# A change to a kernel

A Trainium2 kernel in raw Bass. Each change is traced through the code before it is run; then its result is given, and at the end why.

## The inputs

The reference program's inputs, by name, type and shape:

~~~text
x: float32 [2, 2048, 512]
ctx_2048: float32 [2, 128, 1024]
mask_S_fk1: float32 [2048]
mask_S_fk0: float32 [2048]
L0_xattn_Wq: float32 [512, 1024]
L0_xattn_Wk: float32 [1024, 1024]
L0_xattn_Wv: float32 [1024, 1024]
L0_xattn_Wo: float32 [1024, 512]
L0_xattn_bo: float32 [512]
L0_xattn_token_indices_A: int32 [2]
L0_xattn_token_indices_B: int32 [2]
L1_xattn_Wq: float32 [512, 1024]
L1_xattn_Wk: float32 [1024, 1024]
L1_xattn_Wv: float32 [1024, 1024]
L1_xattn_Wo: float32 [1024, 512]
L1_xattn_bo: float32 [512]
L1_xattn_token_indices_A: int32 [2]
L1_xattn_token_indices_B: int32 [2]
~~~

## The kernel

This version passes the check below. Parts that the changes do not touch are left out, as marked.

~~~python
from contextlib import ExitStack
import concourse.bass as bass
from concourse import mybir
F32 = mybir.dt.float32
F32R = mybir.dt.float32r
I32 = mybir.dt.int32
ALU = mybir.AluOpType
ACT = mybir.ActivationFunctionType
AX_X = mybir.AxisListType.X
P = 128
LAYERS = 2
SUPPRESS = 20.0
def two_cross_attentions(nc, xT, ctxT, masks, Wk, Wv, Wq, Wo, bo, idx, yT):
    C, ROWS = xT.shape
    CT, BT = ctxT.shape
    HW = masks.shape[1]
    INNER = Wk.shape[2]
    B = ROWS // HW
    T = BT // B
    NI = idx.shape[1] // (2 * LAYERS)
    D = 64
    H = INNER // D
    PAIRS = H // 2
    Q = 512
    NCH = ROWS // Q
    CPB = HW // Q
    TOTAL = LAYERS * NCH
    XT = C // P
    KTL = CT // P
    NB = Q // P
    SCALE = float(D) ** -0.5
    SUP = 64
    MRW = 96
# ... lines 34 to 41 stand in the diff
    with ExitStack() as ctx:
        def sb(name, shape, dt):
            return ctx.enter_context(nc.sbuf_tensor(name, shape, dt))
        def sem(name):
            return ctx.enter_context(nc.semaphore(name))
        wq_hi = sb("wq_hi", [P, PAIRS, XT, P], F32R)
        wq_lo = sb("wq_lo", [P, PAIRS, XT, P], F32R)
        wo_hi = sb("wo_hi", [P, 2, XT, 4, P], F32R)
        wo_lo = sb("wo_lo", [P, 2, XT, 4, P], F32R)
        km = sb("km", [P, H, T], F32R)
        kt = sb("kt", [P, H, T], F32R)
        v = sb("v", [P, INNER], F32)
        x_f = sb("x_f", [P, XT, Q], F32)
        x_hi = sb("x_hi", [P, XT, Q], F32R)
        x_lo = sb("x_lo", [P, XT, Q], F32R)
# ... lines 57 to 62 left out
        res = sb("res", [P, XT, Q], F32)
        w_st = sb("w_st", [P, 2, 4, P], F32)
        rec = sb("rec", [P, Q], F32)
        rec_hi = sb("rec_hi", [P, Q], F32R)
        rec_lo = sb("rec_lo", [P, Q], F32R)
        sup_c = sb("sup_c", [P, Q], F32R)
        mneg = sb("mneg", [P, 2, NB, 32], F32)
        ident = sb("ident", [P, P], F32)
        rsel = sb("rsel", [P, 4, P], F32R)
# ... lines 72 to 79 stand in the diff
        s_lo = [o_lo[:, 2 * i:2 * i + 2, :].rearrange("p a b -> p (a b)") for i in range(4)]
        k_hi = qt[:, :, :, :].rearrange("p a b n -> p (a b n)")
        k_lo = qe[:, :, :, :].rearrange("p a b n -> p (a b n)")
        v_s = probs[:, 0:2, :, :].rearrange("p b n c -> p b (n c)")
        tok = rec
        ind = probs[:, 2, :, :].rearrange("p a n -> p (a n)")
        ind_a, ind_b, ind_n = (ind[:, i * T:(i + 1) * T] for i in range(3))
        idx_f = ind[:, 3 * T:3 * T + 2 * LAYERS * NI]
        idx_w = ind[:, 3 * T + 32:3 * T + 32 + 2 * LAYERS * NI]
        row_s = ind[:, 3 * T + 64:3 * T + 128]
        ints = probs[:, 3, 0, :].bitcast(I32)
        ext = sup_c[:, :].rearrange("p (l a t) -> p l a t", l=LAYERS, a=2)
        MR = 2 * HW // P
        m_f, m_hi, m_lo = w_st[0:MR, 0, 0, :], rec_hi[0:MR, 0:P], rec_lo[0:MR, 0:P]
        banks = [ctx.enter_context(nc.psum_tensor(f"bank{i}", [P, 512], F32)) for i in range(8)]
        q_ps, bc_ps, out_ps = banks[0], banks[2], banks[3]
# ... lines 96 to 103 stand in the diff
        w_used = sem("w_used")
        k_hi_done = sem("k_hi_done")
        k_lo_done = sem("k_lo_done")
        k_out = sem("k_out")
        v_done = sem("v_done")
        v_out = sem("v_out")
        consts = sem("consts")
        pool_c = sem("pool_c")
        small_in = sem("small_in")
        sup_out = sem("sup_out")
        ext_out = sem("ext_out")
        x_in = sem("x_in")
        x_hi_done = sem("x_hi_done")
        x_lo_done = sem("x_lo_done")
        sup_in = sem("sup_in")
        km_in = [sem(f"km_in{i}") for i in range(2)]
        kt_in = [sem(f"kt_in{i}") for i in range(2)]
        v_in = [sem(f"v_in{i}") for i in range(2)]
        q_done = sem("q_done")
# ... lines 123 to 142 left out
        out_done = sem("out_done")
        res_done = sem("res_done")
        r_in = [sem(f"r_in{i}") for i in range(XT)]
        y_out = [sem(f"y_out{i}") for i in range(XT)]
        sl_in = [[sem(f"{w}_sl_in{i}") for i in range(2)] for w in ("wq", "wo")]
        sl_hi = [sem("wq_sl_hi"), sem("wo_sl_hi")]
        sl_lo = [sem("wq_sl_lo"), sem("wo_sl_lo")]
# ... lines 150 to 157 stand in the diff
        def need(eng, s, count):
            if not isinstance(count, int) or count > 0:
                eng.wait_ge(s, count)
        def pair(g, s, off):
            i = s + off
            dg, i = i // PAIRS, i % PAIRS
            c = g + dg
            if isinstance(c, int) and not 0 <= c < TOTAL:
                return None
            return c * PAIRS + i, c, i
        def chunks(eng, step):
            for s in (6, 7):
                step(-1, s, 0)
            for layer in range(LAYERS):
                g0 = layer * NCH
                alone = range(2) if layer == 0 else range(g0, g0 + 1)
                for g in alone:
                    for s in range(PAIRS):
                        step(g, s, layer)
                with eng.Fori(alone[-1] + 1, g0 + NCH - 1) as g:
                    for s in range(PAIRS):
                        step(g, s, layer)
                for s in range(PAIRS):
                    step(g0 + NCH - 1, s, layer)
            for s in range(PAIRS):
                step(TOTAL, s, LAYERS - 1)
        def layer_of(g, layer):
# ... lines 185 to 228 stand in the diff
                need(sp, x_lo_done, XT * c)
                src = xT if layer == 0 else x1_d
                if layer:
                    for t in range(XT):
                        sp.wait_ge(y_out[t], 16 * (c - NCH + 1))
                col = (c - layer * NCH) * Q
                sp.dma_start(x_f[:, :, :], src[:, bass.ds(col, Q)].rearrange("(t p) n -> p t n", p=P)).then_inc(x_in, 16)
            def load_sup(c):
# ... lines 237 to 254 stand in the diff
                cs = slice(half * 512, (half + 1) * 512)
                sp.dma_start(v[:, cs], v_d[lb, :, cs]).then_inc(v_in[half], 16)
            def load_res(c, t, layer):
# ... lines 258 to 276 stand in the diff
                here = inside or 0 <= g < TOTAL
                before = inside or g >= 1
                if here and nxt:
                    if s == 0:
                        load_x(g + 1, layer_of(g + 1, layer))
# ... lines 282 to 310 stand in the diff
                    dst = yT if lc == LAYERS - 1 else x1_d
                    sp.wait_ge(res_done, PAIRS * c + s + 1)
                    sp.dma_start(dst[t * P:(t + 1) * P, bass.ds((c - lc * NCH + 1) * Q - Q, Q)], res[:, t, :]).then_inc(y_out[t], 16)
            chunks(sp, step)
            for t in range(XT):
# ... lines 316 to 326 stand in the diff
                            pe.wait_ge(k_lo_done, 4 * l)
                        for m in range(PAIRS):
                            for i, (wt, cx) in enumerate(parts):
                                mm = pe.matmul(banks[m // 2][:, (m % 2) * BT:(m % 2 + 1) * BT],
                                               wt[:, m * P:(m + 1) * P], cx[:, kk, :],
                                               start=(kk == 0 and i == 0 and m % 2 == 0),
                                               stop=(kk == KTL - 1 and i == 2), skip_group_check=True)
                    else:
                        if w == KTL and l:
                            pe.wait_ge(v_done, 4 * l)
                        for b in range(B):
                            for nh in range(2):
                                for i, (wt, cx) in enumerate(parts):
                                    mm = pe.matmul(banks[4 + 2 * b + nh][:, :], cx[:, kk, b * T:(b + 1) * T],
                                                   wt[:, nh * 512:(nh + 1) * 512],
# ... lines 342 to 354 stand in the diff
                    pe.wait_ge(mrow_done, 2 * k + h + 1)
                    need(pe, p_done, 2 * k + h - 1)
                    hd = 2 * i + h
                    pe.matmul(lg_ps[h][:, :], km[:, hd, :], qe[:, i % 2, h, :], start=True, stop=False)
                    pe.matmul(lg_ps[h][:, :], kt[:, hd, :], qt[:, i % 2, h, :], start=False, stop=True)\
                      .then_inc(lg_done, 1)
            def spread(k, c, i):
                if i % 4 == 0:
                    pe.wait_ge(rec_done, 2 * c + i // 4 + 1)
                need(pe, on_done, k)
                pe.matmul(bc_ps[:, :], rsel[:, i % 4, :], rec_hi[:, :], start=True, stop=False)
# ... lines 366 to 375 stand in the diff
                for n in range(NB):
                    mm = pe.matmul(mx_ps[h][:, n * T:(n + 1) * T], qe[:, i % 2, h, n * P:(n + 1) * P],
                                   km[:, 2 * i + h, :], start=True, stop=True)
# ... lines 379 to 384 left out
            def probs_v(k, c, i):
# ... lines 386 to 388 left out
                need(pe, oun_done, k)
                for h in range(2):
                    hd = 2 * i + h
                    mm = pe.matmul(pv_ps[h * D:(h + 1) * D, :], v[:, hd * D:(hd + 1) * D], probs[:, i % 4, h, :],
                                   start=True, stop=True)
                mm.then_inc(pv_done, 1)
            def denominators(k, c, i):
                rnd = (i // 2) % 2
                if rnd == 0:
                    need(pe, rec_raw, 2 * c + i // 4)
# ... lines 399 to 402 left out
            def project_q(k, c, i):
                if i == 0:
                    pe.wait_ge(x_hi_done, XT * (c + 1))
                if isinstance(c, int) and c == NCH:
                    pe.wait_ge(sl_lo[0], i + 1)
                need(pe, qhi_done, 2 * k)
                need(pe, qlo_done, 2 * k)
                n = 0
                for wt, xx in ((wq_hi, x_hi), (wq_lo, x_hi), (wq_hi, x_lo)):
                    if i == 0 and xx is x_lo:
                        pe.wait_ge(x_lo_done, XT * (c + 1))
                    for t in range(XT):
                        mm = pe.matmul(q_ps[:, :], wt[:, i, t, :], xx[:, t, :], start=(n == 0), stop=(n == 3 * XT - 1))
                        n += 1
# ... lines 417 to 424 stand in the diff
                        pe.wait_ge(o_done, PAIRS * c + 4 * hf + kk + 1)
                    for n, (wt, oo) in enumerate(((wo_hi, o_hi), (wo_lo, o_hi), (wo_hi, o_lo))):
                        mm = pe.matmul(out_ps[:, :], wt[:, hf, t, kk, :], oo[:, 4 * hf + kk, :],
                                       start=(kk == 0 and n == 0), stop=(kk == 3 and n == 2))
                mm.then_inc(out_done, 1)
            def step(g, s, layer):
                now, ahead, far = pair(g, s, 0), pair(g, s, 1), pair(g, s, AHEAD)
                last, norm, unit = pair(g, s, -1), pair(g, s, -NORM), pair(g, s, -PAIRS)
# ... lines 433 to 444 left out
                if unit:
                    project_out(*unit, layer_of(unit[1], layer))
                if ahead:
                    turn_maxima(*ahead)
                if far:
                    project_q(*far)
# ... lines 451 to 500 stand in the diff
                    nc.scalar.activation(probs[:, i % 4, h, :], lg_ps[h][:, :], ACT.Exp).then_inc(p_done, 1)
            def q_dup(k, c, i):
                act.wait_ge(qhi_done, 2 * k + 2)
                nc.scalar.copy(qt[0:D, i % 2, :, :], qe[0:D, i % 2, :, :]).then_inc(qdup_done, 1)
            def copy_o(k, c, i):
                act.wait_ge(pv_done, k + 1)
                need(act, o_done, k - 3)
                nc.scalar.copy(o_f[:, i % 4, :], pv_ps[:, :]).then_inc(oun_done, 1)
            def max_rows(k, c, i):
# ... lines 510 to 525 stand in the diff
                    q_hi(*ahead)
                if now:
                    exps(*now)
                if ahead:
                    q_dup(*ahead)
                if s == 6 and (not isinstance(g, int) or 0 <= g < TOTAL - 1):
                    split_x(g + 1)
                if ahead:
                    max_rows(*ahead)
                if last:
# ... lines 536 to 544 stand in the diff
            chain = [0]
            def link(ins):
# ... lines 547 to 569 stand in the diff
                    link(nc.vector.scalar_tensor_tensor(out=dst, in0=row_s[:, 0:1], scalar=float(hi), in1=dst,
                                                        op0=ALU.is_lt, op1=ALU.mult))
                for n, lo in enumerate((SUP, SUP + 2)):
                    is_row(row_s[:, 1 + n:2 + n], lo, lo + 2)
                for h in range(2):
                    is_row(row_s[:, 3 + h:4 + h], MRW + h, MRW + h + 1)
                for n in range(4):
                    for h in range(2):
                        r = 32 * (2 * (n % 2) + h) + n // 2
                        c0 = 5 + 2 * n + h
# ... lines 580 to 626 stand in the diff
                for h in range(2):
                    dve.wait_ge(qhi_done, 2 * k + h + 1)
                    need(dve, lg_done, 2 * k + h - 3)
                    nc.vector.tensor_tensor(qt[D:P, i % 2, h, :], q_ps[h * D:(h + 1) * D, :], qe[0:D, i % 2, h, :],
                                            ALU.subtract).then_inc(qlo_done, 1)
            def row_max(k, c, i, h):
                dve.wait_ge(mx_done, 2 * k + h + 1)
                if h == 0:
                    need(dve, mt_done, k - 1)
                nc.vector.tensor_reduce(mneg[:, i % 2, :, h], mx_ps[h][:, :].rearrange("p (n t) -> p n t", t=T), AX_X,
                                        ALU.max, negate=True).then_inc(mred_done, 1)
            def normalise(k, c, i):
                dve.wait_ge(bc_done, k + 1)
                dve.wait_ge(oun_done, k + 1)
                nc.vector.tensor_tensor(o_f[:, i % 4, :], o_f[:, i % 4, :], bc_ps[:, :], ALU.mult).then_inc(on_done, 1)
            def split_o(k, c, i):
                need(dve, out_done, PAIRS * c + 4 * (i // 4) - 4)
# ... lines 644 to 646 left out
                nc.vector.tensor_tensor(o_lo[:, i, :], o_f[:, i % 4, :], o_hi[:, i, :], ALU.subtract).then_inc(o_done, 1)
            def reciprocals(k, c, i):
# ... lines 649 to 651 left out
                need(dve, bc_done, 4 * n)
# ... lines 653 to 655 left out
                nc.vector.tensor_tensor(rec_lo[:, :], rec[:, :], rec_hi[:, :], ALU.subtract).then_inc(rec_done, 1)
            def add_out(k, c, i, lc):
                hf, t = i // 4, i % 4
                dve.wait_ge(out_done, k + 1)
                if hf == 0:
                    dve.wait_ge(r_in[t], 16 * (c + 1))
                    ins = nc.vector.scalar_tensor_tensor(out=res[:, t, :], in0=out_ps[:, :], scalar=bo_s[:, lc, t:t + 1],
                                                         in1=res[:, t, :], op0=ALU.add, op1=ALU.add)
                else:
# ... lines 665 to 678 stand in the diff
                    q_lo(*ahead)
                    row_max(*ahead, 0)
                if norm and s % 4 == 0:
# ... lines 682 to 685 left out
                if s == 6 and (not isinstance(g, int) or 0 <= g < TOTAL - 1):
                    split_x(g + 1)
# ... lines 688 to 690 left out
                if last and last[2] % 4 == 3:
                    reciprocals(*last)
                if unit:
# ... lines 694 to 702 stand in the diff
            nc.gpsimd.iota(ints[:, 64:64 + T], pattern=[[1, T]], base=0, channel_multiplier=0).then_inc(pool_c, 1)
            nc.gpsimd.iota(ints[:, 32:33], pattern=[[0, 1]], base=0, channel_multiplier=1).then_inc(pool_c, 1)
            nc.gpsimd.memset(mneg[:, :, :, :], 0.0).then_inc(pool_c, 1)
            for r in range(2):
                nc.gpsimd.memset(ssel[:, r, 0:1], 1.0 - r).then_inc(pool_c, 1)
                nc.gpsimd.memset(ssel[:, r, 1:2], float(r)).then_inc(pool_c, 1)
# ... lines 709 to 719 stand in the diff
            pool.wait_ge(k_out, 16 * K_STORES * LAYERS)
            def rows(k, c, i):
                need(pool, lg_done, 2 * k - 2)
                if i == 0:
                    pool.wait_ge(sup_in, 16 * (c + 1))
                for h in range(2):
                    src = sup_c[SUP:P, :].bitcast(F32)
                    nc.gpsimd.tensor_tensor(qe[SUP:P, i % 2, h, :], src, src, ALU.add).then_inc(mz_done, 1)
            def step(g, s, layer):
                far = pair(g, s, AHEAD)
                if far:
                    rows(*far)
            chunks(pool, step)
def kernel(**inputs):
# ... lines 734 to 739 left out
    arrays = {
        "xT": np.ascontiguousarray(a["x"].reshape(Bn * HWn, Cn).T),
        "ctxT": np.ascontiguousarray(a["ctx_2048"].reshape(-1, a["ctx_2048"].shape[-1]).T),
        "masks": np.stack([a["mask_S_fk1"], a["mask_S_fk0"]]),
        "Wk": np.stack([a[l + "Wk"] for l in lay]),
        "Wv": np.stack([a[l + "Wv"] for l in lay]),
        "Wq": np.stack([a[l + "Wq"] for l in lay]),
        "Wo": np.stack([a[l + "Wo"] for l in lay]),
        "bo": np.ascontiguousarray(np.stack([a[l + "bo"] for l in lay]).reshape(-1, P).T),
        "idx": np.concatenate([a[l + "token_indices_" + s] for l in lay for s in "AB"])[None, :],
    }
    nc = bacc.Bacc("TRN2", target_bir_lowering=False, num_devices=1)
    args = [nc.dram_tensor(n, x.shape, mybir.dt.from_np(x.dtype), kind="ExternalInput").ap() for n, x in arrays.items()]
    yT = nc.dram_tensor("yT", (Cn, Bn * HWn), F32, kind="ExternalOutput").ap()
# ... lines 754 to 756 left out
~~~

## The check

Each version is built for the chip and then run in the instruction-level simulator with its race detector on. The run must end, and the outputs must be finite and agree with the reference within bounds. A version can fail by a data race, a semaphore race, a deadlock, NaN or inf, wrong values, a read of memory that it has not written, or a refusal by the build. The simulator fills memory that was never written with NaN and refuses most reads of bytes that still belong to an earlier tile.

## Change 1, to the kernel above

~~~diff
--- before.py
+++ after.py
@@ -34,8 +34,9 @@
     AHEAD = 2
     NORM = 5
     assert T == P and PAIRS == 8 and XT == 4 and NB == 4 and NCH == 8 and B == 2
-    km_d = nc.dram_tensor("km_d", (LAYERS * B, P, H * T), F32, kind="Internal").ap()
-    kt_d = nc.dram_tensor("kt_d", (LAYERS * B, P, H * T), F32, kind="Internal").ap()
+    kh_d = nc.dram_tensor("kh_d", (LAYERS * B, P, PAIRS * T), F32, kind="Internal").ap()
+    kl_d = nc.dram_tensor("kl_d", (LAYERS * B, P, PAIRS * T), F32, kind="Internal").ap()
+    ext_d = nc.dram_tensor("ext_d", (LAYERS, P - SUP, H * T), F32, kind="Internal").ap()
     v_d = nc.dram_tensor("v_d", (LAYERS * B, T, INNER), F32, kind="Internal").ap()
     sup_d = nc.dram_tensor("sup_d", (4, HW), F32, kind="Internal").ap()
     x1_d = nc.dram_tensor("x1_d", (C, ROWS), F32, kind="Internal").ap()
@@ -72,8 +73,8 @@
         ssel = sb("ssel", [P, 2, 32], F32)
         bo_s = sb("bo_s", [P, LAYERS, XT], F32)
         c_f = x_f[:, :, :].rearrange("p a (b n) -> p (a b) n", n=BT)
-        c_hi = x_hi[:, :, :].rearrange("p a (b n) -> p (a b) n", n=BT)
-        c_lo = x_lo[:, :, :].rearrange("p a (b n) -> p (a b) n", n=BT)
+        c_hi = wo_hi[:, 0, :, :, :].rearrange("p a b n -> p (a b n)").rearrange("p (k n) -> p k n", n=BT)
+        c_lo = wo_lo[:, 0, :, :, :].rearrange("p a b n -> p (a b n)").rearrange("p (k n) -> p k n", n=BT)
         stage = [res[:, 0:2, :], res[:, 2:4, :], o_f[:, 0:2, :], o_f[:, 2:4, :]]
         stage = [s.rearrange("p a b -> p (a b)") for s in stage]
         s_hi = [o_hi[:, 2 * i:2 * i + 2, :].rearrange("p a b -> p (a b)") for i in range(4)]
@@ -96,8 +97,9 @@
         lg_ps = [banks[4], banks[5]]
         mx_ps = [banks[1], lg_ps[1]]
         pv_ps, sum_ps = banks[6], banks[7]
-        c_in = sem("c_in")
-        c_split = sem("c_split")
+        c_in = [sem(f"c_in{i}") for i in range(4)]
+        c_hi_done = sem("c_hi_done")
+        c_lo_done = sem("c_lo_done")
         w_in = [sem(f"w_in{i}") for i in range(4)]
         w_hi_done = sem("w_hi_done")
         w_lo_done = sem("w_lo_done")
@@ -150,8 +152,12 @@
         block = ctx.enter_context(nc.Block())
         W_TILES = 2 * KTL
         KV = LAYERS * W_TILES
-        K_STORES = 3 * 2 * B
-        EXTRA = 8
+        K_STORES = 2 * B
+        TILES = [(0, w) for w in range(W_TILES)]
+        for w in range(W_TILES):
+            TILES.append((1, w))
+            if w % 4 == 3:
+                TILES.append((None, w // 4))
         BIAS_STEPS = 4
         DVE_CONSTS = BIAS_STEPS + 5 + 8 + 24 + LAYERS * (2 * (1 + 2 * NI) + 2 + 4)
         POOL_CONSTS = 10
@@ -185,44 +191,17 @@
             return g // NCH if isinstance(g, int) else layer
         @block.sync
         def _(sp):
-            sp.dma_start(c_f, ctxT.rearrange("(k p) n -> p k n", p=P)).then_inc(c_in, 16)
-            def w_load(w, l):
-                need(sp, w_lo_done, l * W_TILES + w - 3)
+            def w_load(n):
+                need(sp, w_lo_done, n - 3)
+                l, w = TILES[n]
                 kk = w % KTL
-                src = (Wk if w < KTL else Wv)[l, kk * P:(kk + 1) * P, :]
-                sp.dma_start(stage[w % 4], src).then_inc(w_in[w % 4], 16)
-            def layer_loads(l, first):
-                for w in range(W_TILES):
-                    w_load(w, l)
-                    if w == 1 and first:
-                        sp.dma_start(m_f, masks.rearrange("a (r n) -> (a r) n", n=P)).then_inc(small_in, 16)
-                        sp.dma_start(ints[:, 0:2 * LAYERS * NI],
-                                     idx.partition_broadcast(P)).then_inc(small_in, 16)
-                        sp.dma_start(bo_s[:, :, :], bo.rearrange("p (l t) -> p l t", t=XT)).then_inc(small_in, 16)
-                    if w == W_TILES - 4:
-                        need(sp, k_hi_done, 4 * (l + 1))
-                        need(sp, k_lo_done, 4 * (l + 1))
-                        for part, dst, row in ((k_hi, km_d, 0), (k_lo, kt_d, 0), (k_hi, kt_d, D)):
-                            src = part.bitcast(F32).rearrange("p (m b t) -> p m b t", m=PAIRS, b=B)
-                            for b in range(B):
-                                rows = dst[l * B + b, row:row + D, :].rearrange("d (m h t) -> d m h t", h=2, t=T)
-                                for h in range(2):
-                                    sp.dma_start(rows[:, :, h, :], src[h * D:(h + 1) * D, :, b, :]).then_inc(k_out, 16)
-            layer_loads(0, True)
-            layer_loads(1, False)
-            for j in range(8):
-                need(sp, w_lo_done, KV + j - 3)
-                if j < 4:
-                    src, dst = Wq[0, j * P:(j + 1) * P, :], stage[j % 4]
-                else:
-                    src = Wo[0, (j - 4) * 2 * P:(j - 3) * 2 * P, :].rearrange("(a p) n -> p a n", p=P)
-                    dst = stage[j % 4].rearrange("p (a n) -> p a n", a=2)
-                sp.dma_start(dst, src).then_inc(w_in[j % 4], 16)
-            sp.wait_ge(consts, BIAS_STEPS)
-            for i, part in enumerate((m_hi, m_lo)):
-                for a in range(2):
-                    sp.dma_start(sup_d[2 * a + i, :].rearrange("(r n) -> r n", n=P),
-                                 part[a * MR // 2:(a + 1) * MR // 2, :].bitcast(F32)).then_inc(sup_out, 16)
+                src = Wq[0, w * P:(w + 1) * P, :] if l is None else (Wk if w < KTL else Wv)[l, kk * P:(kk + 1) * P, :]
+                sp.dma_start(stage[n % 4], src).then_inc(w_in[n % 4], 16)
+            for i in range(4):
+                ks = slice(2 * i, 2 * i + 2)
+                sp.dma_start(c_f[:, ks, :], ctxT[2 * i * P:(2 * i + 2) * P, :].rearrange("(k p) n -> p k n", p=P))\
+                  .then_inc(c_in[i], 16)
+                w_load(i)
             def index(value):
                 return value if isinstance(value, int) else sp.snap(value)
             def load_x(c, layer):
@@ -237,18 +216,21 @@
                 at = index(c % CPB)
                 need(sp, mz_done, 2 * PAIRS * c)
                 sp.dma_start(sup_c[SUP:SUP + 4, :].bitcast(F32), sup_d[:, bass.ds(at * Q, Q)]).then_inc(sup_in, 16)
-            def load_k(c, half):
+            def load_k(c, half, layer):
                 lb = index(c // CPB)
                 need(sp, lg_done, 2 * (PAIRS * (c - 1) + 4 * (half + 1)))
+                heads = slice(half * 8, half * 8 + 8)
                 hs = slice(half * 8 * T, (half + 1) * 8 * T)
-                dst = km[:, half * 8:half * 8 + 8, :].rearrange("p h t -> p (h t)").bitcast(F32)
-                if isinstance(c, int) and c == 0:
-                    sp.dma_start(dst[SUP:P, :], km_d[lb, SUP:P, hs]).then_inc(km_in[half], 16)
-                else:
-                    sp.dma_start(dst[SUP:SUP + 4, :], km_d[lb, SUP:SUP + 4, hs]).then_inc(km_in[half], 16)
-                sp.dma_start(dst[0:D, :], km_d[lb, 0:D, hs]).then_inc(km_in[half], 16)
-                sp.dma_start(kt[:, half * 8:half * 8 + 8, :].rearrange("p h t -> p (h t)").bitcast(F32),
-                             kt_d[lb, :, hs]).then_inc(kt_in[half], 16)
+                ms = slice(half * 4 * T, (half + 1) * 4 * T)
+                end = P if isinstance(c, int) and c == 0 else SUP + 4
+                sp.dma_start(km[SUP:end, heads, :].rearrange("p h t -> p (h t)").bitcast(F32),
+                             ext_d[layer, 0:end - SUP, hs]).then_inc(km_in[half], 16)
+                for dst, k_d, done in ((km[0:D, heads, :], kh_d, km_in), (kt[0:D, heads, :], kl_d, kt_in),
+                                       (kt[D:P, heads, :], kh_d, kt_in)):
+                    dst = dst.rearrange("d (m h) t -> d h m t", h=2).bitcast(F32)
+                    for h in range(2):
+                        sp.dma_start(dst[:, h, :, :], k_d[lb, h * D:(h + 1) * D, ms].rearrange("d (m t) -> d m t", t=T))\
+                          .then_inc(done[half], 16)
             def load_v(c, half):
                 lb = index(c // CPB)
                 need(sp, pv_done, PAIRS * (c - 1) + 4 * (half + 1))
@@ -258,19 +240,42 @@
                 need(sp, y_out[t], 16 * c)
                 src = xT if layer == 0 else x1_d
                 sp.dma_start(res[:, t, :], src[t * P:(t + 1) * P, bass.ds((c - layer * NCH + 1) * Q - Q, Q)]).then_inc(r_in[t], 16)
-            sp.wait_ge(c_split, 4)
-            load_x(0, 0)
+            for n in range(4, len(TILES)):
+                w_load(n)
+                l, w = TILES[n]
+                if n == 6:
+                    sp.wait_ge(c_lo_done, 4)
+                    load_x(0, 0)
+                if n == 8:
+                    sp.wait_ge(consts, BIAS_STEPS)
+                    for i, part in enumerate((m_hi, m_lo)):
+                        for a in range(2):
+                            sp.dma_start(sup_d[2 * a + i, :].rearrange("(r n) -> r n", n=P),
+                                         part[a * MR // 2:(a + 1) * MR // 2, :].bitcast(F32)).then_inc(sup_out, 16)
+                if l is not None and w == W_TILES - 3:
+                    for part, dst, split in ((k_hi, kh_d, k_hi_done), (k_lo, kl_d, k_lo_done)):
+                        sp.wait_ge(split, 4 * (l + 1))
+                        for b in range(B):
+                            sp.dma_start(dst[l * B + b, :, :].rearrange("p (m t) -> p m t", t=T),
+                                         part.rearrange("p (m b t) -> p m b t", b=B, t=T)[:, :, b, :].bitcast(F32))\
+                              .then_inc(k_out, 16)
+                if l == 1 and w == 1:
+                    sp.wait_ge(k_out, 16 * K_STORES)
+                    sp.wait_ge(ext_out, 16 * LAYERS)
+                    load_k(0, 0, 0)
+                if l == 1 and w == 2:
+                    load_k(0, 1, 0)
+                if l == 1 and w == 5:
+                    sp.wait_ge(v_out, 16)
+                    load_v(0, 0)
+                    load_v(0, 1)
+                if l == 1 and w == 6:
+                    sp.wait_ge(sup_out, 16 * 4)
+                    sp.wait_ge(pool_c, POOL_CONSTS)
+                    load_sup(0)
             sp.wait_ge(k_out, 16 * K_STORES * LAYERS)
-            sp.wait_ge(ext_out, 16 * LAYERS * B)
-            load_k(0, 0)
-            load_k(0, 1)
-            sp.wait_ge(v_out, 16 * B * LAYERS)
-            load_v(0, 0)
-            load_v(0, 1)
-            sp.wait_ge(sup_out, 16 * 4)
-            sp.wait_ge(pool_c, POOL_CONSTS)
-            load_sup(0)
-            sp.wait_ge(w_lo_done, KV + EXTRA)
+            sp.wait_ge(v_out, 16 * LAYERS)
+            sp.wait_ge(w_lo_done, len(TILES))
             def step(g, s, layer):
                 inside = not isinstance(g, int)
                 nxt = inside or g + 1 < TOTAL
@@ -282,29 +287,30 @@
                     if s == 5:
                         load_sup(g + 1)
                     if s == 4:
-                        load_k(g + 1, 0)
+                        load_k(g + 1, 0, layer_of(g + 1, layer))
                     if s == 5:
                         load_v(g + 1, 0)
                 if here and before:
                     if s == 0:
-                        load_k(g, 1)
+                        load_k(g, 1, layer_of(g, layer))
                     if s == 1:
                         load_v(g, 1)
                 if before and s == 0:
                     load_res(g - 1, XT - 1, layer_of(g - 1, layer))
                 if here and s >= 5:
                     load_res(g, s - 5, layer_of(g, layer))
-                if here and isinstance(g, int):
+                if isinstance(g, int):
                     if g == NCH - 1:
                         need(sp, sl_lo[0], s - 1)
                         sp.dma_start(w_st[:, s % 2, :, :], Wq[1, :, s * P:(s + 1) * P].rearrange("(k p) n -> p k n", p=P))\
                           .then_inc(sl_in[0][s % 2], 16)
-                    if g == NCH:
-                        if s == 0:
+                    if g in (0, NCH):
+                        l = g // NCH
+                        if l and s == 0:
                             sp.wait_ge(sl_lo[0], PAIRS)
-                        need(sp, sl_lo[1], s - 1)
+                        need(sp, sl_lo[1], l * PAIRS + s - 1)
                         hf, t = s // 4, s % 4
-                        src = Wo[1, hf * 4 * P:(hf + 1) * 4 * P, t * P:(t + 1) * P]
+                        src = Wo[l, hf * 4 * P:(hf + 1) * 4 * P, t * P:(t + 1) * P]
                         sp.dma_start(w_st[:, s % 2, :, :], src.rearrange("(k p) n -> p k n", p=P)).then_inc(sl_in[1][s % 2], 16)
                 if before and s >= 4:
                     t, c, lc = s - 4, g - 1, layer_of(g - 1, layer)
@@ -316,11 +322,12 @@
                 sp.wait_ge(y_out[t], 16 * TOTAL)
         @block.tensor
         def _(pe):
-            pe.wait_ge(c_split, 4)
             for l in range(LAYERS):
                 for w in range(W_TILES):
                     n, kk, sl = l * W_TILES + w, w % KTL, w % 4
-                    pe.wait_ge(w_lo_done, n + 1)
+                    if not l and w < KTL and w % 2 == 0:
+                        pe.wait_ge(c_lo_done, w // 2 + 1)
+                    pe.wait_ge(w_lo_done, TILES.index((l, w)) + 1)
                     parts = ((s_hi[sl], c_hi), (s_lo[sl], c_hi), (s_hi[sl], c_lo))
                     if w < KTL:
                         if w == 0 and l:
@@ -342,13 +349,12 @@
                                                    start=(kk == 0 and i == 0), stop=(kk == KTL - 1 and i == 2))
                     mm.then_inc(w_used, 1)
             pe.wait_ge(k_lo_done, 4 * LAYERS)
-            pe.wait_ge(v_done, 4 * LAYERS)
-            pe.wait_ge(w_lo_done, KV + EXTRA)
+            pe.wait_ge(w_lo_done, len(TILES))
             pe.wait_ge(consts, DVE_CONSTS)
             pe.wait_ge(pool_c, POOL_CONSTS)
             def logits(k, c, i):
                 if i % 4 == 0:
-                    pe.wait_ge(kt_in[i // 4], 16 * (c + 1))
+                    pe.wait_ge(kt_in[i // 4], 64 * (c + 1))
                 pe.wait_ge(qdup_done, k + 1)
                 for h in range(2):
                     pe.wait_ge(qlo_done, 2 * k + h + 1)
@@ -366,10 +372,12 @@
                 pe.matmul(bc_ps[:, :], rsel[:, i % 4, :], rec_lo[:, :], start=False, stop=True).then_inc(bc_done, 1)
             def maxima(k, c, i, h):
                 if i % 4 == 0 and h == 0:
-                    pe.wait_ge(km_in[i // 4], 32 * (c + 1))
+                    pe.wait_ge(km_in[i // 4], 48 * (c + 1))
                 if h == 0:
                     pe.wait_ge(mz_done, 2 * k + 2)
                     need(pe, mrow_done, 2 * k)
+                elif isinstance(k, int) and k == 0:
+                    pe.wait_ge(v_done, 4 * LAYERS)
                 else:
                     need(pe, p_done, 2 * k)
                 pe.wait_ge(qhi_done, 2 * k + h + 1)
@@ -417,8 +425,7 @@
                 mm.then_inc(q_done, 1)
             def project_out(k, c, i, lc):
                 hf, t = i // 4, i % 4
-                if lc:
-                    pe.wait_ge(sl_lo[1], i + 1)
+                pe.wait_ge(sl_lo[1], lc * PAIRS + i + 1)
                 need(pe, res_done, k)
                 for kk in range(4):
                     if t == 0:
@@ -451,50 +458,52 @@
             chunks(pe, step)
         @block.scalar
         def _(act):
-            act.wait_ge(c_in, 16)
-            nc.scalar.copy(c_hi[:, 0:4, :], c_f[:, 0:4, :]).then_inc(c_split, 1)
-            nc.scalar.copy(c_hi[:, 4:8, :], c_f[:, 4:8, :]).then_inc(c_split, 1)
-            for n in range(KV + EXTRA):
-                l, w, sl = n // W_TILES, n % W_TILES, n % 4
+            act.dma_start(m_f, masks.rearrange("a (r n) -> (a r) n", n=P)).then_inc(small_in, 16)
+            act.dma_start(ints[:, 0:2 * LAYERS * NI], idx.partition_broadcast(P)).then_inc(small_in, 16)
+            act.dma_start(bo_s[:, :, :], bo.rearrange("p (l t) -> p l t", t=XT)).then_inc(small_in, 16)
+            def split_x(c):
+                act.wait_ge(x_in, 16 * (c + 1))
+                need(act, q_done, PAIRS * c)
+                for t in range(XT):
+                    nc.scalar.copy(x_hi[:, t, :], x_f[:, t, :]).then_inc(x_hi_done, 1)
+            for n, (l, w) in enumerate(TILES):
+                sl = n % 4
+                if n < 4:
+                    act.wait_ge(c_in[n], 16)
+                    nc.scalar.copy(c_hi[:, 2 * n:2 * n + 2, :], c_f[:, 2 * n:2 * n + 2, :]).then_inc(c_hi_done, 1)
                 act.wait_ge(w_in[sl], 16 * (n // 4 + 1))
-                if n < KV:
-                    need(act, w_used, n - 3)
-                    nc.scalar.copy(s_hi[sl], stage[sl]).then_inc(w_hi_done, 1)
+                if l is not None:
+                    need(act, w_used, l * W_TILES + w - 3)
+                    nc.scalar.copy(s_hi[w % 4], stage[sl]).then_inc(w_hi_done, 1)
                 else:
-                    j = n - KV
-                    if j < 4:
-                        dst = wq_hi[:, :, j, :]
-                        src = stage[sl].rearrange("p (m c) -> p m c", c=P)
-                    else:
-                        dst = wo_hi[:, (j - 4) // 2, :, 2 * (j % 2):2 * (j % 2) + 2, :]
-                        src = stage[sl].rearrange("p (a t c) -> p t a c", a=2, c=P)
-                    nc.scalar.copy(dst, src).then_inc(w_hi_done, 1)
-                if n < KV and w == KTL + 1:
+                    nc.scalar.copy(wq_hi[:, :, w, :], stage[sl].rearrange("p (m c) -> p m c", c=P)).then_inc(w_hi_done, 1)
+                if l == 1 and w == 2:
+                    split_x(0)
+                if l is not None and w == KTL + 1:
                     act.wait_ge(w_used, l * W_TILES + KTL)
                     if l:
                         act.wait_ge(k_out, 16 * K_STORES * l)
                     for m in range(4):
                         nc.scalar.mul(k_hi[:, m * 512:(m + 1) * 512], banks[m][:, :], SCALE).then_inc(k_hi_done, 1)
-                if n in (W_TILES + 1, KV + 1):
-                    lv = n // W_TILES - 1
+                if (l, w) == (1, 1) or n == len(TILES) - 1:
+                    lv = int(w != 1)
                     act.wait_ge(w_used, (lv + 1) * W_TILES)
                     if lv:
-                        act.wait_ge(v_out, 16 * B * lv)
+                        act.wait_ge(v_out, 16 * lv)
                     for m in range(4):
                         nc.scalar.copy(v_s[:, m // 2, (m % 2) * 512:(m % 2 + 1) * 512], banks[4 + m][:, :]).then_inc(v_done, 1)
                     act.wait_ge(v_done, 4 * (lv + 1))
-                    for b in range(B):
-                        act.dma_start(v_d[lv * B + b, :, :], v_s[:, b, :]).then_inc(v_out, 16)
+                    act.dma_start(v_d[lv * B:(lv + 1) * B, :, :].rearrange("b t n -> t b n"), v_s).then_inc(v_out, 16)
             act.wait_ge(k_out, 16 * K_STORES * LAYERS)
-            act.wait_ge(v_out, 16 * B * LAYERS)
-            act.wait_ge(w_used, KV)
-            act.wait_ge(w_lo_done, KV + EXTRA)
+            act.wait_ge(w_lo_done, len(TILES))
             def q_hi(k, c, i):
                 act.wait_ge(q_done, k + 1)
                 for h in range(2):
                     need(act, lg_done, 2 * k + h - 3)
                     nc.scalar.copy(qe[0:D, i % 2, h, :], q_ps[h * D:(h + 1) * D, :]).then_inc(qhi_done, 1)
             def exps(k, c, i):
+                if isinstance(k, int) and k == 0:
+                    act.wait_ge(v_out, 16 * LAYERS)
                 need(act, sum_done, PAIRS // 2 * c + i // 2 - 1)
                 for h in range(2):
                     act.wait_ge(lg_done, 2 * k + h + 1)
@@ -510,16 +519,10 @@
                 act.wait_ge(mt_done, k + 1)
                 for h in range(2):
                     nc.scalar.copy(qe[MRW:P, i % 2, h, :], mx_ps[0][0:32, :]).then_inc(mrow_done, 1)
-            def split_x(c):
-                act.wait_ge(x_in, 16 * (c + 1))
-                need(act, q_done, PAIRS * c)
-                for t in range(XT):
-                    nc.scalar.copy(x_hi[:, t, :], x_f[:, t, :]).then_inc(x_hi_done, 1)
             def slice_hi(which, n, slot, dst, s_used, used):
                 act.wait_ge(sl_in[which][slot], 16 * (n // 2 + 1))
                 act.wait_ge(s_used, used)
                 nc.scalar.copy(dst, w_st[:, slot, :, :]).then_inc(sl_hi[which], 1)
-            split_x(0)
             def step(g, s, layer):
                 now, ahead, last = pair(g, s, 0), pair(g, s, 1), pair(g, s, -1)
                 if ahead:
@@ -536,9 +539,11 @@
                     copy_o(*last)
                 if isinstance(g, int) and g == NCH - 1:
                     slice_hi(0, s, s % 2, wq_hi[:, s, :, :], q_done, PAIRS * g + s + 1)
+                if isinstance(g, int) and g == 0:
+                    slice_hi(1, s, s % 2, wo_hi[:, s // 4, s % 4, :, :], w_used, KV)
                 if isinstance(g, int) and g == NCH:
                     for n in ([s - 1] if s else []) + ([s] if s == PAIRS - 1 else []):
-                        slice_hi(1, n, n % 2, wo_hi[:, n // 4, n % 4, :, :], out_done, PAIRS * (g - 1) + n + 1)
+                        slice_hi(1, PAIRS + n, n % 2, wo_hi[:, n // 4, n % 4, :, :], out_done, PAIRS * (g - 1) + n + 1)
             chunks(act, step)
         @block.vector
         def _(dve):
@@ -547,23 +552,16 @@
                 chain[0] += 1
                 ins.then_inc(consts, 1)
                 dve.wait_ge(consts, chain[0])
-            dve.wait_ge(c_split, 2)
-            for i in range(2):
-                nc.vector.tensor_tensor(c_lo[:, 4 * i:4 * i + 4, :], c_f[:, 4 * i:4 * i + 4, :],
-                                        c_hi[:, 4 * i:4 * i + 4, :], ALU.subtract).then_inc(c_split, 1)
             def bias_rows():
-                dve.wait_ge(small_in, 16 * 3)
                 rows = m_f
                 link(nc.vector.tensor_scalar(rows, rows, -1.0, 1.0, ALU.mult, ALU.add))
                 link(nc.vector.tensor_scalar(rows, rows, -SUPPRESS / 2, None, ALU.mult))
                 link(nc.vector.tensor_copy(m_hi, rows))
                 link(nc.vector.tensor_tensor(m_lo, rows, m_hi, ALU.subtract))
-            def const_tables():
+            def selectors():
                 dve.wait_ge(pool_c, 2)
-                link(nc.vector.tensor_copy(idx_f, ints[:, 0:2 * LAYERS * NI]))
                 link(nc.vector.tensor_copy(tok[:, 0:T], ints[:, 64:64 + T]))
                 link(nc.vector.tensor_copy(row_s[:, 0:1], ints[:, 32:33]))
-                link(nc.vector.tensor_scalar(idx_w, idx_f, float(T), None, ALU.add))
                 link(nc.vector.tensor_scalar(ident[:, :], tok[:, 0:P], row_s[:, 0:1], None, ALU.is_equal))
                 def is_row(dst, lo, hi):
                     link(nc.vector.tensor_scalar(dst, row_s[:, 0:1], float(lo), None, ALU.is_ge))
@@ -580,47 +578,55 @@
                         is_row(row_s[:, c0:c0 + 1], r, r + 1)
                         link(nc.vector.tensor_scalar(rsel[:, n, h * D:(h + 1) * D], tok[:, 0:D], 0.0,
                                                      row_s[:, c0:c0 + 1], ALU.mult, ALU.add))
-                for l in range(LAYERS):
-                    for a, dst in enumerate((ind_a, ind_b)):
-                        link(nc.vector.memset(dst, 0.0))
-                        for n in range(NI):
-                            at = (2 * l + a) * NI + n
-                            for col in (idx_f, idx_w):
-                                link(nc.vector.scalar_tensor_tensor(out=dst, in0=tok[:, 0:T], scalar=col[:, at:at + 1],
-                                                                    in1=dst, op0=ALU.is_equal, op1=ALU.max))
-                    link(nc.vector.tensor_scalar(ind_n, ind_b, -1.0, 1.0, ALU.mult, ALU.add))
-                    link(nc.vector.tensor_tensor(ind_a, ind_a, ind_n, ALU.mult))
-                    for h in range(2):
-                        link(nc.vector.tensor_scalar(ind_n, ind_a, row_s[:, 1:2], row_s[:, 3 + h:4 + h], ALU.mult, ALU.add))
-                        link(nc.vector.scalar_tensor_tensor(out=ext[:, l, h, :], in0=ind_b, scalar=row_s[:, 2:3], in1=ind_n,
-                                                            op0=ALU.mult, op1=ALU.add))
-            for n in range(KV + EXTRA):
-                l, w, sl = n // W_TILES, n % W_TILES, n % 4
+            def token_set(l, a, dst):
+                link(nc.vector.memset(dst, 0.0))
+                for n in range(NI):
+                    at = (2 * l + a) * NI + n
+                    for col in (idx_f, idx_w):
+                        link(nc.vector.scalar_tensor_tensor(out=dst, in0=tok[:, 0:T], scalar=col[:, at:at + 1],
+                                                            in1=dst, op0=ALU.is_equal, op1=ALU.max))
+            def indicators(l):
+                link(nc.vector.tensor_scalar(ind_n, ind_b, -1.0, 1.0, ALU.mult, ALU.add))
+                link(nc.vector.tensor_tensor(ind_a, ind_a, ind_n, ALU.mult))
+                for h in range(2):
+                    link(nc.vector.tensor_scalar(ind_n, ind_a, row_s[:, 1:2], row_s[:, 3 + h:4 + h], ALU.mult, ALU.add))
+                    link(nc.vector.scalar_tensor_tensor(out=ext[:, l, h, :], in0=ind_b, scalar=row_s[:, 2:3], in1=ind_n,
+                                                        op0=ALU.mult, op1=ALU.add))
+            def split_x(c):
+                for t in range(XT):
+                    dve.wait_ge(x_hi_done, XT * c + t + 1)
+                    nc.vector.tensor_tensor(x_lo[:, t, :], x_f[:, t, :], x_hi[:, t, :], ALU.subtract).then_inc(x_lo_done, 1)
+            selectors()
+            for n, (l, w) in enumerate(TILES):
+                sl = n % 4
+                if n < 4:
+                    dve.wait_ge(c_hi_done, n + 1)
+                    ks = slice(2 * n, 2 * n + 2)
+                    nc.vector.tensor_tensor(c_lo[:, ks, :], c_f[:, ks, :], c_hi[:, ks, :], ALU.subtract).then_inc(c_lo_done, 1)
                 dve.wait_ge(w_hi_done, n + 1)
-                if n < KV:
-                    nc.vector.tensor_tensor(s_lo[sl], stage[sl], s_hi[sl], ALU.subtract).then_inc(w_lo_done, 1)
+                if l is not None:
+                    nc.vector.tensor_tensor(s_lo[w % 4], stage[sl], s_hi[w % 4], ALU.subtract).then_inc(w_lo_done, 1)
                 else:
-                    j = n - KV
-                    if j < 4:
-                        dst, hi = wq_lo[:, :, j, :], wq_hi[:, :, j, :]
-                        src = stage[sl].rearrange("p (m c) -> p m c", c=P)
-                        nc.vector.tensor_tensor(dst, src, hi, ALU.subtract).then_inc(w_lo_done, 1)
-                    else:
-                        a0 = 2 * (j % 2)
-                        dst = wo_lo[:, (j - 4) // 2, :, a0:a0 + 2, :]
-                        hi = wo_hi[:, (j - 4) // 2, :, a0:a0 + 2, :]
-                        src = stage[sl].rearrange("p (a t c) -> p t a c", a=2, c=P)
-                        nc.vector.tensor_tensor(dst, src, hi, ALU.subtract).then_inc(w_lo_done, 1)
-                if n == 3:
+                    nc.vector.tensor_tensor(wq_lo[:, :, w, :], stage[sl].rearrange("p (m c) -> p m c", c=P), wq_hi[:, :, w, :],
+                                            ALU.subtract).then_inc(w_lo_done, 1)
+                if n == 4:
+                    dve.wait_ge(small_in, 16 * 3)
+                    link(nc.vector.tensor_copy(idx_f, ints[:, 0:2 * LAYERS * NI]))
+                    link(nc.vector.tensor_scalar(idx_w, idx_f, float(T), None, ALU.add))
                     bias_rows()
-                if n == 5:
-                    const_tables()
-                if n < KV and w == KTL + 1:
+                if l == 0 and w in (5, 8, 11, 14):
+                    a = (w - 5) // 3
+                    token_set(a // 2, a % 2, (ind_a, ind_b)[a % 2])
+                    if a % 2:
+                        indicators(a // 2)
+                if l == 1 and w == 2:
+                    split_x(0)
+                if l is not None and w == KTL + 1:
                     for m in range(4):
                         dve.wait_ge(k_hi_done, 4 * l + m + 1)
-                        nc.vector.scalar_tensor_tensor(out=k_lo[:, m * 512:(m + 1) * 512], in0=banks[m][:, :], scalar=SCALE,
-                                                       in1=k_hi[:, m * 512:(m + 1) * 512], op0=ALU.mult,
-                                                       op1=ALU.subtract).then_inc(k_lo_done, 1)
+                        ms = slice(m * 512, (m + 1) * 512)
+                        nc.vector.scalar_tensor_tensor(out=k_lo[:, ms], in0=banks[m][:, :], scalar=SCALE, in1=k_hi[:, ms],
+                                                       op0=ALU.mult, op1=ALU.subtract).then_inc(k_lo_done, 1)
             assert chain[0] == DVE_CONSTS, chain[0]
             dve.wait_ge(k_out, 16 * K_STORES * LAYERS)
             def q_lo(k, c, i):
@@ -665,14 +671,9 @@
                     dve.wait_ge(res_done, k - 3)
                     ins = nc.vector.tensor_tensor(res[:, t, :], out_ps[:, :], res[:, t, :], ALU.add)
                 ins.then_inc(res_done, 1)
-            def split_x(c):
-                for t in range(XT):
-                    dve.wait_ge(x_hi_done, XT * c + t + 1)
-                    nc.vector.tensor_tensor(x_lo[:, t, :], x_f[:, t, :], x_hi[:, t, :], ALU.subtract).then_inc(x_lo_done, 1)
             def slice_lo(which, n, slot, dst, hi):
                 dve.wait_ge(sl_hi[which], n + 1)
                 nc.vector.tensor_tensor(dst, w_st[:, slot, :, :], hi, ALU.subtract).then_inc(sl_lo[which], 1)
-            split_x(0)
             def step(g, s, layer):
                 ahead, last, norm, unit = pair(g, s, 1), pair(g, s, -1), pair(g, s, -NORM), pair(g, s, -PAIRS)
                 if ahead:
@@ -694,9 +695,11 @@
                     add_out(*unit, layer_of(unit[1], layer))
                 if isinstance(g, int) and g == NCH - 1:
                     slice_lo(0, s, s % 2, wq_lo[:, s, :, :], wq_hi[:, s, :, :])
+                if isinstance(g, int) and g == 0:
+                    slice_lo(1, s, s % 2, wo_lo[:, s // 4, s % 4, :, :], wo_hi[:, s // 4, s % 4, :, :])
                 if isinstance(g, int) and g == NCH:
                     for n in ([s - 1] if s else []) + ([s] if s == PAIRS - 1 else []):
-                        slice_lo(1, n, n % 2, wo_lo[:, n // 4, n % 4, :, :], wo_hi[:, n // 4, n % 4, :, :])
+                        slice_lo(1, PAIRS + n, n % 2, wo_lo[:, n // 4, n % 4, :, :], wo_hi[:, n // 4, n % 4, :, :])
             chunks(dve, step)
         @block.gpsimd
         def _(pool):
@@ -709,11 +712,10 @@
                 nc.gpsimd.memset(ssel[:, r, 2:32], 1.0 - r).then_inc(pool_c, 1)
             pool.wait_ge(consts, DVE_CONSTS)
             for l in range(LAYERS):
-                for b in range(B):
-                    rows = km_d[l * B + b, SUP:P, :].rearrange("p (m n) -> p m n", m=PAIRS)
-                    src = ext[SUP:P, l, :, :].bitcast(F32).rearrange("p a t -> p (a t)").unsqueeze(1).to_broadcast([P - SUP, PAIRS, 2 * T])
-                    pool.dma_start(rows, src).then_inc(ext_out, 16)
-            pool.wait_ge(ext_out, 16 * LAYERS * B)
+                rows = ext_d[l, :, :].rearrange("p (m n) -> p m n", m=PAIRS)
+                src = ext[SUP:P, l, :, :].bitcast(F32).rearrange("p a t -> p (a t)").unsqueeze(1).to_broadcast([P - SUP, PAIRS, 2 * T])
+                pool.dma_start(rows, src).then_inc(ext_out, 16)
+            pool.wait_ge(ext_out, 16 * LAYERS)
             pool.wait_ge(pool_c, POOL_CONSTS - 1)
             nc.gpsimd.memset(sup_c[SUP:P, :].bitcast(F32), 0.0).then_inc(pool_c, 1)
             pool.wait_ge(pool_c, POOL_CONSTS)
~~~

### Trace

1. The diff, hunk by hunk.
 - DRAM: `km_d`/`kt_d` become `kh_d`, `kl_d`, `ext_d`.
 - `c_hi`/`c_lo` move from `x_hi`/`x_lo` to `wo_hi[:, 0]`/`wo_lo[:, 0]`.
 - Semaphores: `c_in` becomes four; `c_split` becomes `c_hi_done` and `c_lo_done`.
 - `TILES` replaces `KV + EXTRA`; `K_STORES = 2 * B`.
 - SP: `w_load(n)`, a new `load_k`, and the first loads and `sup_d` stores moved into the tile loop; Wo of layer 0 goes through `w_st` at g = 0.
 - PE: waits on `c_lo_done`, `TILES.index`, `kt_in` 64, `km_in` 48, and `v_done` at the first h = 1 maxima.
 - ACT: small loads, earlier `split_x(0)`, one V store per layer, Wo slices at g = 0.
 - DVE: `const_tables` splits into `selectors`, `token_set` and `indicators`; `selectors()` now precedes the loop and `bias_rows()` sits at n == 4.
 - Pool: one `ext_d` store per layer.

2. Shapes. `wo_hi[:, 0]` holds 4·4·128 = 2048 columns, which is 8·256, so `c_hi` is [P, 8, 256]. `kh_d[lb]` is [128, 1024], and `part[..., b, :]` is 128 × 8 × 128, equal. In `load_k`, `km[0:D, heads, :]` splits 8 heads into m = 4, h = 2, and each source slice has 64 × 4 × 128. The counts are 1 + 2 = 3 DMAs on `km_in` (48) and 2 + 2 = 4 on `kt_in` (64). All agree.

3. Tile ring. `TILES` has 16 + 20 = 36 entries; (1, w) stands at 16 + w + w//4. `need(sp, w_lo_done, n - 3)` at n = 4 asks 1, so tile 0 is split before stage 0 is rewritten. At n = 20, (None, 0), it asks 17, so tile 16 is split. `s_hi[w % 4]` for (1, 0) asks `w_used` 13, so tile 12 is consumed. PE waits for `TILES.index((l, w)) + 1`, for (1, 4) 22. The ring closes.

4. Context. Is `c_hi` complete before PE reads it? PE at w = 0, 2, 4, 6 waits for `c_lo_done` 1, 2, 3, 4, and DVE increments that only after `c_hi_done` n + 1. `load_x(0, 0)` overwrites `c_f` after `sp.wait_ge(c_lo_done, 4)`. Wo slices overwrite `c_hi` only after `w_used` KV, and `slice_lo` follows `sl_hi`. Closed.

5. `w_st` and Wo slices. At g = 0 slot s%2 is reloaded after `sl_lo[1]` ≥ s − 1. At g = 8 the counts continue: load 8 + s asks `sl_lo[1]` ≥ 7 + s, and ACT asks (8 + n)//2 + 1 loads of the slot, 5 for n = 0. `project_out` waits for `lc * PAIRS + i + 1`. Does g = 0 deadlock? SP at s = 5 waits for `mz_done` 16; Pool's rows for pair 7 wait for `lg_done` 12, i.e. logits of pair 5 in PE step 5, whose inputs ACT and DVE made in step 4. No cycle shows.

6. Constant chain. Each `link` adds one to `consts` and waits for it, so the values count DVE constants in program order. Previously `bias_rows()` ran at n == 3 and `const_tables()` at n == 5, so `consts` ≥ 4 meant that the four bias instructions were done. Now `selectors()` runs first: its first links are `tok`, `row_s[:, 0:1]`, `ident`, then those of `is_row`. So `consts` reaches 4 inside `selectors()`, with no tile split yet. `BIAS_STEPS = 4` is unchanged.

7. Who still uses that count? SP at n == 8:
 `sp.wait_ge(consts, BIAS_STEPS)` and then four DMAs from `m_hi` and `m_lo`, which are `rec_hi[0:MR, 0:P]` and `rec_lo[0:MR, 0:P]`. Does anything else on SP order them after the writes? `w_load(8)` needs `w_lo_done` 5. On DVE at n = 4 the order is: `s_lo[0]` subtract with `then_inc(w_lo_done, 1)` (count 5), then `dve.wait_ge(small_in, 48)`, `idx_f`, `idx_w`, then the four of `bias_rows()`. Count 5 therefore comes before every bias instruction. `c_lo_done` 4, waited for at n == 6, is from n = 3, earlier still. `w_load(7)` asks 4. No wait on SP covers `tensor_copy(m_hi, rows)` or the `m_lo` subtract.

8. By hand: DVE finishes tile 4, `w_lo_done` = 5. SP wakes, issues tile 8, passes the `consts` wait, whose value is already far above 4, and issues the reads of `rec_hi` and `rec_lo`. DVE meanwhile has six linked instructions to run, the fifth writing `m_hi` and the sixth `m_lo`. The Trainium skill says that engines are independent and meet only through semaphores, so the DMA reads and the DVE writes are unordered. Even if tile 8 were delayed, no happens-before edge exists. The bytes may also still be unwritten at the read.

9. Is the wait elsewhere rescued? `load_sup(0)` waits for `sup_out` 64, which orders the later read of `sup_d`, not the stores after the DVE writes. The count assertion still holds: `selectors` keeps three of the five single links, n == 4 adds two and then four. So the build's own check does not notice.

10. Remaining moves. `load_k(0, 0, 0)` at (1, 1) waits for `k_out` 64, exactly layer 0's four stores, issued at w = 13; layer 1's four are issued later. `ext_out` 32 needs all constants, finished at l = 0, w = 14, before SP reaches n = 17, with no dependence on SP beyond tile 14. `load_v` waits for `v_out` 16 from ACT at (1, 1). ACT rewrites `v_s` after `v_out` 16. `exps` for k = 0 waits for `v_out` 32. PE writes bank 5 at first h = 1 after `v_done` 8; bank 1 and bank 0 after `k_lo_done` 8. These close.

11. Weighing. The one fault is the stale threshold: SP's stores of `m_hi`/`m_lo` are unordered with the DVE writes on every schedule. The race detector should report it as a data race; an unwritten read is the second way it could surface, since the DMA probably reads before the writes. Forecast: the version fails by a data race on `rec_hi`/`rec_lo`.

Verdict before the run: it fails with a data race (chance of passing: 3 in 100).

### Result

The version failed with a data race.

~~~text
RaceCondition: Single-core race (core 0)
WRITE(rec_hi) without proper synchronization with prior op READ(rec_hi) that updates sup_out to 16, but this WRITE only waited on sup_out >= 0. The prior op is SDMA packets on HWDGE queue of SP (qSPDynamicHW) engines 0,1,2,3,4,5,6,7,8,9,10,11,12,13,14,15 (#14 on engine 0).
Prior Instruction I-73 :  SP DMACopy wait:S[consts]>=4 out=[dt.float32@sup_d_set:[[128, 16], [1, 128]]] in=[dt.float32@rec_hi_set:[[512, 16], [1, 128]]] queue=qSPDynamicHW mode=Copy oob_is_err=True cce_op=AluOpType.bypass single_packet=False ant_dge_precooked=True  update:S[sup_out]+=16
Current Instruction I-7069 : DVE TensorCopy wait:S[consts]>=39 out=[dt.float32r@rec_hi_set:[[512, 32], [1, 128]]] in=[dt.float32@w_st_set:[[1024, 32], [1, 128]]]  update:S[consts]++1
~~~

## Trying a fix

Steps 6 to 8 found it: I-73 reads `rec_hi` after `consts` >= 4, while the `m_hi` copy I-7069 waits for 39. `selectors()` gives 35 links, the index pair 37, `bias_rows()` ends at 41. SP must wait for 41; the instruction order can stay.

~~~diff
--- before.py
+++ after.py
@@ -248,5 +248,5 @@
                     load_x(0, 0)
                 if n == 8:
-                    sp.wait_ge(consts, BIAS_STEPS)
+                    sp.wait_ge(consts, BIAS_STEPS + 5 + 8 + 24)
                     for i, part in enumerate((m_hi, m_lo)):
                         for a in range(2):
~~~

Count 41 is the completion of the `m_lo` subtract, so all four stores follow both writes; later increments come after the counted ones. The new wait cannot close a cycle: DVE reaches 41 after tile 4, with `small_in` from ACT and `pool_c` from Pool, none needing tile 9. `BIAS_STEPS` and the final count assertion stay as they are. The remaining risk is a second fault in the many moved loads, which the early stop could have hidden. Chance of passing: 88 in 100.

The patched version passed the check.

The run showed no race or other failure in the simulator; the patched version was not run on a chip. The patch cures the fault: the stores now wait for both writes. It adds no ordering to the tile loads, since `w_load(9)` already asks `w_lo_done` 6, which follows the bias links on DVE. Moving the stores to n == 9 would have used that order instead (not run).

## Why change 1 failed

The deciding rule is that a wait orders a read after a write only if its threshold covers the producer's own increment or one that is ordered after it, on the same or another semaphore; it follows from the code. Before the change, `bias_rows()` held the first four links of `consts`, so the threshold covered both writes. The Trainium skill's architecture page calls unsynchronised access between engines a real hazard, so a chip could store stale bytes as mask rows (not run).

The trace in hindsight. Steps 6 to 8 decided it, and the message bears them out. The unwritten read named in step 8 was not the first report.

Step 10 is false where it says that the constants finish "before SP reaches n = 17". `w_load(17)` asks `w_lo_done` 14, which tile 13 supplies, while the last `token_set` and `indicators` follow tile 14's split. SP can arrive first and wait at `ext_out`; tile 14 is already issued, so that causes no deadlock.

Step 5's "No cycle shows" leans on step bodies that are left out. The patched version's pass shows that no deadlock follows there.

To carry over. When instructions are moved ahead of others on a shared running semaphore, recount every fixed threshold on it that another engine waits for, and check that it still lies at or after the producer's increment, or that another wait orders the two; an assertion on the total does not see the shift.
